# A change to a kernel

A Trainium2 kernel in raw Bass. Each change is traced through the code before it is run; then its result is given, and at the end why.

## The inputs

From the reference program:

~~~python
kernel_name = 'mk_vit_tower_d1_tok_img512_r4_1c4fde'
~~~

The reference program's inputs, by name, type and shape:

~~~text
x: float32 [8, 512, 64, 2]
L0_tok_w1: float32 [64, 8]
L0_tok_w2: float32 [64, 8]
L0_tok_w3: float32 [64, 64]
L0_tok_w4: float32 [64, 8]
L0_tok_w5: float32 [64, 8]
L0_tok_w6: float32 [64, 64]
L0_tok_w7: float32 [64, 8]
L0_tok_w8: float32 [64, 8]
L0_tok_w9: float32 [64, 64]
L0_tok_w10: float32 [64, 8]
L0_tok_w11: float32 [64, 8]
L0_tok_w12: float32 [64, 64]
L0_tok_alpha: float32 [1]
L0_tok_gamma: float32 [1]
L0_attn_norm_g: float32 [128]
L0_attn_norm_b: float32 [128]
L0_attn_W_in: float32 [256, 128]
L0_attn_W_res: float32 [256, 256]
L0_attn_A: float32 [256]
L0_attn_W_B: float32 [256, 128]
L0_attn_w_delta: float32 [128]
L0_attn_b_delta: float32 []
L0_attn_ro_g: float32 [256]
L0_attn_ro_b: float32 [256]
L0_attn_W_ro: float32 [128, 256]
L0_attn_b_ro: float32 [128]
L0_attn_W_gate: float32 [128, 128]
L0_attn_b_gate: float32 [128]
L0_ffn_Wa: float32 [3, 160, 160]
L0_ffn_ba: float32 [3, 160]
L0_ffn_Ws: float32 [3, 160, 160]
L0_ffn_bs: float32 [3, 160]
~~~

## The kernel

This version passes the check below. Parts that the changes do not touch are left out, as marked.

~~~python
from contextlib import ExitStack
import numpy as np
import concourse.bass as bass
from concourse import mybir
F32 = mybir.dt.float32
F16 = mybir.dt.float16
BF16 = mybir.dt.bfloat16
I32 = mybir.dt.int32
ALU = mybir.AluOpType
ACT = mybir.ActivationFunctionType
AX_X = mybir.AxisListType.X
B, L, C = 8, 512, 64
D = C // 8
P = 128
NA = 4
NQ = L // P
NT = NQ * B
H = 256
NH = H // P
STEPS = 16
BODIES = L // STEPS
SB = STEPS * B
AHEAD = 9
ROW = P // NA
STACK = 3
# ... lines 26 to 30 left out
COLS_AT = GATE_AT + P + 1
MATS = COLS_AT + 3 * NH + 3
ROWS = H + 2 * P + 3
REGIONS = 4
# ... lines 35 to 41 left out
def build(nc, x, w_wall, w_mats, w_rows, out):
    ctx = ExitStack()
    with ctx:
        def sb(name, shape, dt=F32):
            return ctx.enter_context(nc.sbuf_tensor(name, shape, dt))
        def sem(name):
            return ctx.enter_context(nc.semaphore(name))
        ident = sb("ident", [P, P])
        ident16 = sb("ident16", [P, P], F16)
        ballast = sb("ballast", [P, 512], F16)
# ... lines 52 to 60 left out
        cols = mats[:, COLS_AT + 3 * NH:COLS_AT + 3 * NH + 3]
# ... lines 62 to 77 left out
        ys = sb("ys", [P, NH * B, 1 + L])
        early = ys[:, :, :].rearrange("p n t -> p (n t)")
        x_t = early[:, 0:B * L].rearrange("p (b l) -> p b l", b=B)
        wall_sq = early[:, B * L:B * L + 512]
        rounded = early[:, B * L + 512:B * L + 1024].bitcast(F16).rearrange("p (i l) -> p i l", i=2)
        res_abs = early[:, B * L + 1024:B * L + 1536]
        SSM_LEN = NH * (NQ + 1) * B * P
        keep = sb("keep", [P, SSM_LEN + 2 * P])
        values = keep[:, 0:B * NQ * NA * VW // 2].bitcast(F16).rearrange("p (n a w) -> p n a w", a=NA, w=VW)
        q_stack = keep[:, B * NQ * NA * VW // 2:B * NQ * NA * VW // 2 + B * L // 2].bitcast(F16).rearrange("p (b l) -> p b l", b=B)
# ... lines 88 to 119 left out
        x_hat_t = sb("x_hat_t", [P, P])
# ... lines 121 to 123 left out
        xn = sb("xn", [P, B, 1 + L])
# ... lines 125 to 135 left out
        keep_row = sb("keep_row", [P, P])
# ... lines 137 to 146 left out
        ssm = keep[:, 0:SSM_LEN].rearrange("p (m q n) -> p m q n", m=NH, q=NQ + 1)
# ... lines 148 to 151 left out
        r_sq = k32[:, 1280:1280 + H].rearrange("p (m n) -> p m n", m=NH)
        PS = ctx.enter_context(nc.psum_tensor("PS", [P, 8, 512], F32))
        PRE = [PS[:, i, :].rearrange("p (r m t b) -> p r m t b", r=REGIONS, m=NH, b=B) for i in range(2)]
        X = [PS[:, 2 + a, :] for a in range(NA)]
        TURNED16 = X[0].bitcast(F16)[:, 0:P]
        OUT = PS[:, 6, 0:NA * PV].rearrange("p (a w) -> p a w", a=NA)
# ... lines 158 to 164 stand in the diff
        x_loaded = [sem(f"x_loaded_{b}") for b in range(B)]
        const_ready = sem("const_ready")
        ballast_ready = sem("ballast_ready")
        bounds_turned = sem("bounds_turned")
        bounds_spread = sem("bounds_spread")
        bounds_taken = sem("bounds_taken")
# ... lines 171 to 202 left out
        prob_lo_ready = sem("prob_lo_ready")
        pv_done = sem("pv_done")
        o_ready = sem("o_ready")
        inv_ready = sem("inv_ready")
        coef_ready = sem("coef_ready")
        h_ready = sem("h_ready")
# ... lines 209 to 215 stand in the diff
        hat_turned = sem("hat_turned")
        hat_copied = sem("hat_copied")
        xn_ready = sem("xn_ready")
        gated = sem("gated")
        gate_raw = sem("gate_raw")
        gate_ready = sem("gate_ready")
# ... lines 222 to 228 left out
        sigma_ready = sem("sigma_ready")
# ... lines 230 to 264 left out
        FREE, TWO_FREE, FOUR_FREE, EIGHT_FREE, ROWS_FREE = 1, 2, 4, 8, NH * B
# ... lines 266 to 269 left out
        def tiles_at(work, p, newest):
            for lag in range(3):
                j = newest - lag
                if 0 <= j < NT:
                    work(p + STEPS * lag, j)
# ... lines 275 to 277 left out
        def hat_slot(p, j):
            if j % REGIONS < REGIONS - 1:
                return p
            return {23: 22, 24: 23, 25: 24, 27: 25, 28: 27, 29: 27, 31: 29, 33: 32, 36: 35}[p]
        def over_border(j):
            return j >= AHEAD and (j - AHEAD) % REGIONS == REGIONS - 1
        def half_q(c):
            return c // 2
        FIRST_DECAY = NT - AHEAD + 1
        FIRST_READ = FIRST_DECAY + 1
# ... lines 288 to 293 left out
        FED_EARLY = STEPS - 4
# ... lines 295 to 321 left out
        def _(sp):
# ... lines 323 to 326 left out
            sp.wait_ge(h_ready, NT)
# ... lines 328 to 350 left out
        def _(pool):
# ... lines 352 to 358 left out
            pool.sem_inc(sigma_ready, ROWS_FREE)
# ... lines 360 to 365 left out
            g.affine_select(out=ident[:, :], in_=ident[:, :], compare_op=ALU.not_equal, fill=1.0, base=0,
                            pattern=[[-1, P]], channel_multiplier=1).then_inc(const_ready, 1)
            pool.wait_ge(const_ready, 1)
            g.tensor_copy(ident16[:, :], ident[:, :]).then_inc(const_ready, 1)
# ... lines 370 to 373 left out
            g.memset(xn[:, :, 0:1], 0.0)
            g.memset(keep_row[:, :], KEEP)
# ... lines 376 to 378 left out
            g.memset(values[:, :, :, C:PV], 1.0).then_inc(const_ready, 1)
# ... lines 380 to 392 left out
            def gate_scale(j):
                pool.wait_ge(norm_ready, j + 1)
                if j > 1:
                    pool.wait_ge(gate_raw, j - 1)
# ... lines 397 to 399 left out
            def work(p, j):
                i = j + p // STEPS - AHEAD
                if p == hat_slot(25, j):
                    pool.wait_ge(lo_ready, i * STEPS + p % STEPS + 2)
                    norm_root(j)
                if p == hat_slot(28, j):
                    pool.wait_ge(lo_ready, i * STEPS + p % STEPS + 2)
# ... lines 407 to 421 left out
            for j in range(AHEAD - 1):
# ... lines 423 to 426 left out
            for i in range(FIRST_DECAY):
                for p in range(STEPS):
                    tiles_at(work, p, i + AHEAD)
# ... lines 430 to 473 left out
            pool.wait_ge(h_ready, NT)
            pool.wait_ge(gate_scaled, NT)
            pool.wait_ge(k_cols_free, 1)
            for t in range(STEPS):
                body_readouts(readout, t, FIRST_READ)
            for i in range(FIRST_READ + 1, BODIES):
                for t in range(STEPS):
# ... lines 481 to 483 left out
        def _(act):
            a_ = nc.scalar
# ... lines 486 to 488 left out
            def square(b):
                act.wait_ge(x_loaded[b], 16)
                a_.activation(h_all[:, b * NQ:b * NQ + NQ, :].rearrange("p n c -> p (n c)"), x_t[:, b, :], ACT.Square, accum_out=energy[:, b:b + 1]).then_inc(squared, 1)
            def evacuate(b, k):
# ... lines 493 to 495 left out
                if k < 2:
                    if b > 0:
                        act.wait_ge(stacked, n - 3)
                    a_.activation(rounded[:, k, :], PS[:, n % 2, :], ACT.Identity, scale=sign_s[:, k, b:b + 1],
                                  bias=k_bias[:, b:b + 1] if k else 0.0).then_inc(rounded_ready, 1)
                else:
                    if n == 2:
                        act.wait_ge(const_ready, 3)
                    v1 = values[:, b * NQ + 2 * (k - 2):b * NQ + 2 * (k - 2) + 2, :, 0:C].rearrange("p n a c -> p (n a) c")
                    a_.activation(v1, PS[:, n % 2, :].rearrange("p (a c) -> p a c", c=C), ACT.Identity, scale=s_col[:, b:b + 1]
# ... lines 506 to 510 left out
            def weights_of(j, a):
# ... lines 512 to 515 left out
                a_.activation(prob[:, a, :], X[a], ACT.Exp, scale=e_of[j % B])
            def high_part(j, a):
                if j > 0:
                    act.wait_ge(pv_done, (j - 1) * NA + a + 1)
                a_.activation(prob_hi[:, a, :], X[a], ACT.Exp, scale=e_of[j % B]).then_inc(prob_ready, 1)
            def heads(j):
                act.wait_ge(coef_ready, j + 1)
# ... lines 523 to 528 stand in the diff
            def gate_half(j):
                act.wait_ge(gate_ready, j + 1)
                a_.activation(gate_all[:, j, :], gate_all[:, j, :], ACT.Identity, scale=0.5, bias=half_col[:, :]).then_inc(gate_scaled, 1)
            def work(p, j):
                a = of_a(p, 8, 2)
                if a is not None:
                    weights_of(j, a)
# ... lines 536 to 540 left out
                if p == (30 if j == NT - 1 else hat_slot(33, j)) and j >= AHEAD - 1:
                    gate_tanh(j)
                if p == (31 if j == NT - 1 else hat_slot(36, j)) and j >= AHEAD - 1:
                    gate_half(j)
            def scan(t, i, r):
                act.wait_ge(pre_ready, i * STEPS + (t + 1))
                pre = PRE[t % 2][:, r, :, t // 2, :]
                a_.activation(y16[:, :].rearrange("p (m b) -> p m b", m=NH), pre, ACT.Tanh, scale=back).then_inc(y16_ready, 1)
                a_.activation(ys[:, :, bass.ds(i * STEPS + (1 + t), 1)].rearrange("p (m b) o -> p m (b o)", m=NH), pre,
                              ACT.Tanh, scale=back).then_inc(acted, 1)
                a_.activation(kp[:, :].rearrange("p (m b) -> p m b", m=NH), pre, ACT.Copy, scale=keep_scale
# ... lines 552 to 561 left out
            for j in range(AHEAD - 1):
# ... lines 563 to 565 left out
                if j == 0:
                    evacuate(1, 0)
                high_part(j, 1)
                if j == 0:
                    evacuate(1, 1)
                weights_of(j, 2)
                if j + 1 < B:
# ... lines 573 to 578 stand in the diff
                if j + 1 < B:
                    take_scale(j + 1)
                if j > 0:
                    gate_tanh(j - 1)
                if j + 2 < B:
                    evacuate(j + 2, 0)
                    evacuate(j + 2, 1)
                heads(j)
            for p in range(8, STEPS):
                work(p, AHEAD - 1)
                if p == 13:
                    gate_tanh(AHEAD - 2)
# ... lines 591 to 595 left out
            for i in range(FIRST_DECAY):
                for t in range(STEPS):
                    scan(t, i, i % REGIONS)
                    if t == 5 and i < AHEAD - 1:
                        gate_half(i)
                    if (t, i) == (7, 17):
                        act.wait_ge(sp_first, 4)
                        a_.activation(sp_tmp[:, 0, 0:FULL], sp_tmp[:, 0, 0:FULL], ACT.Exp, scale=-1.0).then_inc(sp_first_ready, 1)
                    tiles_at(work, t, i + AHEAD)
            def decay(n):
                c, m = n // 2, n % 2
                act.wait_ge(spread, 4 * c + 4)
                a_.activation(ssm[:, m, 1 + c // 2, (c % 2) * 4 * P:(c % 2) * 4 * P + 4 * P], PS[:, 2 + c % 4, :], ACT.Exp,
                              scale=a_cols[:, m:m + 1]).then_inc(decayed, 1)
            def readout(u, n, e, active, alone=False):
                def norm(j, s):
# ... lines 612 to 614 left out
                    a_.activation(gate_of(j),
                                  h_of(j), ACT.Identity,
                                  scale=ln_small[:, s, 0:1], bias=ln_small[:, s, 2:3]).then_inc(r_out, 1)
                def gelu(j):
                    act.wait_ge(readout_scaled, j + 1 + TWO_FREE)
                    act.wait_ge(h2_ready, j - 1 + TWO_FREE)
                    a_.activation(r_act[:, e, :, :], r_pre[:, e, :, :], ACT.Gelu).then_inc(r_gelu, 1)
                def mean_of(j, r, e):
                    act.wait_ge(read_piece, j * 4 + 2 * r + 2 + EIGHT_FREE)
                    a_.activation(r_mean[:, e, r:r + 1], PS[:, read_banks(j, e) + r, 3 * P:3 * P + 1], ACT.Copy).then_inc(r_mean_ready, 1)
                def spread_of(j, r, e):
# ... lines 626 to 628 left out
                    pairs = PS[:, read_banks(j, e) + r, 0:NH * P].rearrange("p (m n) -> p m n", m=NH)
                    a_.activation(r_sq, pairs, ACT.Square, bias=r_mean[:, e, r:r + 1], accum_out=r_ss[:, e, r:r + 1]
# ... lines 631 to 643 left out
            a_.activation(sp_tmp[:, 0, FULL:NT], sp_tmp[:, 0, FULL:NT], ACT.Exp, scale=-1.0).then_inc(sp_ready, 1)
            act.wait_ge(pv_done, NA * NT)
            for t in range(STEPS):
                scan(t, FIRST_DECAY, FIRST_DECAY % REGIONS)
# ... lines 648 to 650 left out
            for i in range(FIRST_READ, BODIES):
                for t in range(STEPS):
                    scan(t, i, i % REGIONS)
                    if i == FIRST_READ and t < 2:
                        decay(STEPS - 2 + t)
# ... lines 656 to 660 left out
        def _(dve):
# ... lines 662 to 667 left out
            def patterns():
                v.memset(ballast[:, :], 0.0).then_inc(ballast_ready, 1)
                dve.wait_ge(const_ready, 1)
                at = ident[:, :].rearrange("p (a r) -> p a r", a=NA)
                for k, (row, size) in enumerate(((STACK + 2 * D, D), (STACK + D, D), (0, STACK - 1), (STACK - 1, 1))):
                    v.reduce_sum(picked[:, k, :], at[:, :, row:row + size], AX_X)
# ... lines 674 to 677 left out
            def wall_norms():
# ... lines 679 to 685 left out
                seq(v.reduce_max(col_max[:, :], X[0], AX_X))
            def squared_scales(first, last, group):
                dve.wait_ge(energy_summed, group + 1)
                v.tensor_scalar(s_col[:, first:last], MISC[:, first:last], col_max[:, :], 4.0, ALU.mult, ALU.max).then_inc(sc_step, 1)
            def scales(first, last, group):
                size = last - first
                at = slice(first, last)
                dve.wait_ge(sc_root, group + 1)
                seq(v.tensor_scalar(s_col[:, at].bitcast(I32), s_two[:, at].bitcast(I32), 0x7F800000, None, ALU.bitwise_and))
                seq(v.tensor_scalar(s_col[:, at], s_col[:, at], QKV_UP, None, ALU.mult))
                v.reciprocal(inv_s[:, at], s_col[:, at])
                for k in range(2):
                    v.tensor_scalar(sign_s[:, k, at], s_col[:, at], sign[:, k:k + 1], None, ALU.mult)
                    v.tensor_scalar(pick_s[:, k, at], s_col[:, at], pat[:, k:k + 1], None, ALU.mult)
                seq(v.tensor_tensor(s_two[:, at], s_col[:, at], s_col[:, at], ALU.mult))
                seq(v.tensor_scalar(up[:, at], s_two[:, at], SHIFT / SHIFT_UP, UP_MAX, ALU.mult, ALU.min))
                seq(v.tensor_scalar(up[:, at], up[:, at], pat[:, 3:4], None, ALU.mult))
                v.scalar_tensor_tensor(k_bias[:, at], up[:, at], -1.0, shift_pat[:, :].to_broadcast([P, size]), ALU.mult, ALU.add)
                v.scalar_tensor_tensor(e_col[:, at], inv_s[:, at], float(D) ** -0.5, inv_s[:, at], ALU.mult, ALU.mult
                                       ).then_inc(scaled, 1)
            def stack(b, k):
                n_ = b * 4 + k
                dve.wait_ge(rounded_ready, n_ + 1)
                if k < 2:
                    out_, exact = (q_stack, k_stack)[k][:, b, :], pick_s[:, k, b:b + 1]
                    v.scalar_tensor_tensor(out_, PS[:, n_ % 2, :], exact, rounded[:, k, :], ALU.mult, ALU.subtract).then_inc(stacked, 1)
                else:
                    vals = values[:, b * NQ + 2 * (k - 2):b * NQ + 2 * (k - 2) + 2, :, :].rearrange("p n a w -> p (n a) w")
                    v.scalar_tensor_tensor(vals[:, :, PV:VW], PS[:, n_ % 2, :].rearrange("p (a c) -> p a c", c=C), s_col[:, b:b + 1],
# ... lines 715 to 718 left out
            def row_bounds():
                v.tensor_tensor(gate_t[:, P:P + 1], cols[:, 0:1], cols[:, 2:3], ALU.mult)
                v.reduce_max(setup[:, 17:18], ro_tmp[:, :], AX_X)
                seq(v.tensor_scalar(setup[:, 20:22], cols[:, 0:2], -1.0, None, ALU.mult))
                seq(v.tensor_tensor(setup[:, 20:22], setup[:, 20:22], cols[:, 0:2], ALU.max))
                v.scalar_tensor_tensor(setup[:, 18:19], setup[:, 20:21], NORM_MAX, setup[:, 21:22], ALU.mult, ALU.add
                                       ).then_inc(bounds_ready, 1)
                v.tensor_tensor(setup[:, 11:12], cols[:, 1:2], cols[:, 2:3], ALU.mult).then_inc(cvec_ready, 1)
            def all_bounds():
                dve.wait_ge(bounds_turned, 1)
                seq(v.reduce_max(bound_max[0:3, :], X[1][0:3, 0:P], AX_X))
# ... lines 730 to 737 left out
                        v.reciprocal(quarter, quarter).then_inc(inv_a_step, 1)
                if (t, i) == (6, 3):
                    dve.wait_ge(inv_a_step, 5)
                    v.scalar_tensor_tensor(b_t[:, :], b_raw, -1.0, inv_a[:, :], ALU.mult, ALU.mult).then_inc(b_t_ready, 1)
            def readout_gains():
                for m in range(NH):
# ... lines 744 to 756 stand in the diff
                v.tensor_tensor(setup[:, 12:13], SPREAD[:, 3:4], b_delta_col, ALU.add)
                v.tensor_copy(setup[:, 19:22], SPREAD[:, 0:3]).then_inc(bounds_taken, 1)
            def reach_of_sum():
                dve.wait_ge(bounds_taken, 1)
                seq(v.tensor_tensor(setup[:, 22:23], setup[:, 20:21], setup[:, 21:22], ALU.mult))
                seq(v.scalar_tensor_tensor(setup[:, 22:23], setup[:, 22:23], P / H, setup[:, 19:20], ALU.mult, ALU.add))
# ... lines 763 to 788 left out
            def readout_weights():
                dve.wait_ge(projected, 4 * B)
                v.memset(ys[:, :, 0:1], 0.0)
                dve.wait_ge(ro_summed, 1)
                for m in range(NH):
                    v.scalar_tensor_tensor(ro_pair[:, m, 0:P], PS[:, 0, 0:P], -1.0 / H, ro_s[:, m, :], ALU.mult, ALU.add)
                v.tensor_tensor(ro_row[:, :], PS[:, 0, P:2 * P], b_ro_row, ALU.add).then_inc(wt_ready, 1)
            rows4 = shift_rows[:, :].rearrange("p (a r) -> p a r", a=NA)
            shift_hi, shift_lo = (rows4[:, :, n:n + 1].rearrange("p a o -> p (a o)") for n in range(2))
            def top_of(j, a):
                dve.wait_ge(scored, j * NA + a + 1)
                v.reduce_max(top[:, a:a + 1], X[a], AX_X).then_inc(top_ready, 1)
# ... lines 801 to 826 left out
            def head_sums(j):
                dve.wait_ge(o_ready, j + 1)
                for k in range(2):
                    last = v.scalar_tensor_tensor(h_all[:, j, k * C:k * C + C], OUT[:, 2 * k + 1, 0:C], coef[:, 2 * k + 1:2 * k + 2],
                                                  o_mul[:, k, :], ALU.mult, ALU.add)
                last.then_inc(h_ready, 1)
            def moments(j):
                sl = j % 2
                dve.wait_ge(h_ready, j + 1)
# ... lines 836 to 843 left out
            def hat(j):
                sl = j % 2
                dve.wait_ge(norm_ready, j + 1)
                if j > 0:
                    dve.wait_ge(hat_turned, j)
                v.tensor_scalar(x_hat[:, :], h_all[:, j, :], mean_var[:, sl, 0:1], small[:, sl, 2:3], ALU.subtract, ALU.mult
                                ).then_inc(hat_ready, 1)
            def hat_copy(j):
                dve.wait_ge(hat_turned, j + 1)
                if j > 0:
                    dve.wait_ge(gated, j)
                v.tensor_copy(x_hat_t[:, :], MISC[:, 0:P]).then_inc(hat_copied, 1)
            def normed(j):
                b, q = j % B, j // B
                v.tensor_scalar(xn[:, b, 1 + q * P:1 + q * P + P], MISC[:, 0:P], cols[:, 0:1], cols[:, 1:2], ALU.mult, ALU.add).then_inc(xn_ready, 1)
            def difference(j):
                b, q = j % B, j // B
                now, last = (xn[:, b, 1 + q * P - back:1 + q * P - back + P] for back in range(2))
                dst = xd[:, :].rearrange("p (q t b) -> p q t b", q=2, b=B)
                dve.wait_ge(xn_ready, j + 1)
                v.scalar_tensor_tensor(dst[:, q % 2, :, b], last, -KEEP, now, ALU.mult, ALU.add).then_inc(xd_ready, 1)
            def gate_in(j):
                dve.wait_ge(gated, j + 1)
# ... lines 867 to 869 left out
                v.tensor_copy(z_all[:, j:j + 1], MISC[:, P:P + 1])
                v.scalar_tensor_tensor(gate_pre[:, :], MISC[:, 0:P], small[:, j % 2, 4:5], b_gate_row, ALU.mult, ALU.add
                                       ).then_inc(gate_raw, 1)
            def work(p, j):
# ... lines 874 to 893 left out
                if p == hat_slot(29, j):
                    hat_copy(j)
                    normed(j)
                if p == hat_slot(31, j):
                    difference(j)
                    gate_in(j)
            def scan(t, i, r):
                n = i * STEPS + (t + 1)
                dve.wait_ge(acted, n)
                v.tensor_tensor(y_lo[:, :], ys[:, :, bass.ds(i * STEPS + (1 + t), 1)].rearrange("p n o -> p (n o)"), y16[:, :],
                                ALU.subtract).then_inc(lo_ready, 1)
                dve.wait_ge(kp_ready, n + 1)
                if i < FIRST_DECAY:
# ... lines 907 to 912 left out
            def softplus_step(k, cols, step, exp_ready):
                z, small_exp, ratio, square, series = z_all[:, cols], sp_tmp[:, 0, cols], sp_tmp[:, 0, cols], sp_tmp[:, 1, cols], sp_tmp[:, 2, cols]
                if k == 4:
                    dve.wait_ge(exp_ready, 1)
                elif k > 0:
# ... lines 918 to 920 left out
                elif k == 1:
                    one = v.tensor_scalar(square, z, -1.0, None, ALU.mult)
                elif k == 2:
                    one = v.tensor_scalar(delta[:, cols], z, 0.0, None, ALU.max)
                elif k == 3:
                    one = v.tensor_tensor(small_exp, z, square, ALU.max)
                elif k == 4:
                    one = v.tensor_scalar(square, small_exp, 2.0, None, ALU.add)
                elif k == 5:
                    one = v.reciprocal(square, square)
                elif k == 6:
                    one = v.tensor_tensor(ratio, small_exp, square, ALU.mult)
                elif k == 7:
                    one = v.tensor_tensor(square, ratio, ratio, ALU.mult)
                elif k == 8:
                    one = v.tensor_scalar(series, square, 1.0 / 15, None, ALU.mult)
                elif k < 15:
                    one = v.scalar_tensor_tensor(series, series, 1.0 / (2 * (15 - k) + 1), square, ALU.add, ALU.mult)
                elif k == 15:
                    one = v.scalar_tensor_tensor(series, series, 1.0, ratio, ALU.add, ALU.mult)
                else:
                    one = v.scalar_tensor_tensor(delta[:, cols], series, 2.0, delta[:, cols], ALU.mult, ALU.add)
                one.then_inc(step, 1)
            def softplus_first(t, i):
# ... lines 945 to 947 left out
                if (t, i) == (5, 16):
                    dve.wait_ge(gate_raw, FULL)
                if t == 5 and 16 <= i < 22:
                    steps(3 * (i - 16), 3 * (i - 16) + 1)
                if t == (9 if i % REGIONS == REGIONS - 1 else 11) and 16 <= i < 22:
                    steps(3 * (i - 16) + 1, min(17, 3 * (i - 16) + 3))
            def softplus(t, i):
# ... lines 955 to 957 left out
                if (t, i) == (14, FIRST_DECAY - 1):
                    dve.wait_ge(gate_raw, NT)
                    steps(0, 4)
                if (t, i) == (15, FIRST_DECAY - 1):
                    steps(4, 7)
                if i == FIRST_DECAY and t < 3:
# ... lines 964 to 988 stand in the diff
                    half(2 * (i - BODIES + 4) + (t - 7) // 7)
                if i == BODIES - 2 and t % 4 > 1:
                    half(4 + t // 4 * 2 + t % 4 - 2)
                if i == BODIES - 1 and t in (2, 3, 6, 7):
                    half(12 + (2, 3, 6, 7).index(t))
                if i == BODIES - 1 and t in (0, 1, 4, 5):
                    third((0, 1, 4, 5).index(t))
# ... lines 996 to 999 left out
            def last_sums(n, at, size, done):
                m, b = n % NH, n // NH
                dst = sums_last[m].rearrange("p (h k) (s n) -> p h k s n", h=2, s=2)[:, :, b // 2, b % 2, :]
                raw = ys[:, m * B + b, L - P:1 + L]
                first = raw[:, 0:1] if at == 0 else dst[:, (at - 1) // HALF, (at - 1) % HALF:(at - 1) % HALF + 1]
                v.tensor_tensor_scan(dst[:, at // HALF, at % HALF:at % HALF + size], keep_row[:, 0:size], raw[:, 1 + at:1 + at + size], first,
                                     ALU.mult, ALU.add).then_inc(done, 1)
            def half(n):
                dve.wait_ge(sigma_ready, (FULL - B + n // NH) * NH + NH + ROWS_FREE)
                last_sums(n, 0, HALF, sigma_half)
            def third(n):
                dve.wait_ge(sigma_half, n + 1)
                last_sums(n, HALF, THIRD, sigma_third)
            patterns()
            wall_norms()
# ... lines 1015 to 1021 stand in the diff
            all_bounds()
            top_of(0, 0)
            top_of(0, 1)
            squared_scales(1, B, 1)
            top_of(0, 2)
            top_of(0, 3)
# ... lines 1028 to 1035 left out
            for j in range(AHEAD - 1):
# ... lines 1037 to 1040 left out
                if j == 2:
                    reach_of_sum()
                if j == 3:
                    inverse_powers()
                if j == 4:
                    readout_gains()
                if j == 5:
# ... lines 1048 to 1061 stand in the diff
                if j == 3:
                    carry_scales()
                if j == 4:
                    weights_high()
                if j == 5:
                    weights_low()
                if j == 6:
# ... lines 1069 to 1081 left out
            hat(AHEAD - 2)
            hat_copy(AHEAD - 2)
            normed(AHEAD - 2)
            difference(AHEAD - 2)
            readout_weights()
            gate_in(AHEAD - 2)
            for a in range(NA - 1):
                low_part(AHEAD - 1, a)
            for i in range(FIRST_DECAY):
                for t in range(STEPS):
                    scan(t, i, i % REGIONS)
                    if t != 6:
                        sigma(t, i)
                    tiles_at(work, t, i + AHEAD)
# ... lines 1096 to 1100 left out
            def scale_reads(j, r, e):
                dve.wait_ge(r_dev_ready, j + 1 + FREE)
                dve.wait_ge(r_gelu, j - 1 + TWO_FREE)
                return v.scalar_tensor_tensor(r_pre[:, e, r, :], PS[:, read_banks(j, e) + r, 2 * P:3 * P],
                                              r_dev[:, e, r:r + 1], ro_row[:, :], ALU.mult, ALU.add)
            def ssm_row(s, c):
                if half_q(c) == NQ - 1:
                    row = c % 2 * 4 + s % 4
                    pairs = ssm[:, s // 4, NQ, :].rearrange("p (k h s n) -> p k h s n", h=2, s=2, n=HALF)
                    return pairs[:, row // 2, :, row % 2, :]
                return ssm[:, s // 4, half_q(c) + 1, (c % 2) * 4 * P + (s % 4) * P:(c % 2) * 4 * P + (s % 4) * P + P]
            def feed(s, c):
                if s > 0:
                    recur(s - 1, c)
                elif not (isinstance(c, int) and c == 0):
                    recur(7, c - 1)
                feed_scaled(s, c)
            def feed_scaled(s, c):
                dve.wait_ge(ssm_fed, c * 8 + s + 1)
                fed = PS[:, 6 + s % 2, 0:P]
# ... lines 1121 to 1123 left out
            def recur(s, c):
                m, k = s // 4, s % 4
                n = c * 8 + s
                row = ssm_row(s, c)
# ... lines 1128 to 1130 left out
                if half_q(c) == NQ - 1:
                    v.tensor_tensor_scan(row[:, 0, :], row[:, 0, :], PS[:, 6 + s % 2, 0:HALF], first, ALU.mult, ALU.add
                                         ).then_inc(ssm_halved, 1)
                    dve.wait_ge(ssm_halved, n - 8 * 2 * (NQ - 1) + 1)
                    v.tensor_tensor_scan(row[:, 1, :], row[:, 1, :], PS[:, 6 + s % 2, HALF:P], row[:, 0, HALF - 1:HALF], ALU.mult, ALU.add
                                         ).then_inc(ssm_done, 1)
                else:
                    v.tensor_tensor_scan(row, row, PS[:, 6 + s % 2, 0:P], first, ALU.mult, ALU.add).then_inc(ssm_done, 1)
# ... lines 1139 to 1151 left out
            def readout(u, n, e, active, alone=False):
                if 0 in active and alone and u < 2:
                    for row in range(2):
                        n_row = (n - SPLIT) * 4 + u * 2 + row
# ... lines 1156 to 1177 left out
            for t in range(STEPS):
                scan(t, FIRST_DECAY, FIRST_DECAY % REGIONS)
                sigma(t, FIRST_DECAY)
                softplus(t, FIRST_DECAY)
# ... lines 1182 to 1184 left out
            for i in range(FIRST_READ, BODIES):
                for t in range(STEPS):
                    scan(t, i, i % REGIONS)
# ... lines 1188 to 1196 left out
                    elif t % 2 == 1 and f < 8 * 2 * NQ:
# ... lines 1198 to 1201 left out
        def _(pe):
            t_ = nc.tensor
            def project(b, k):
                n = b * 4 + k
                bank = PS[:, n % 2, :]
# ... lines 1207 to 1210 left out
                if k < 2:
                    t_.matmul(bank, wall[:, k * P:k * P + P], x_t[:, b, :], start=True, stop=True).then_inc(projected, 1)
                else:
                    for one in range(2):
                        at = (2 * (k - 2) + one) * P
                        last = t_.matmul(bank[:, one * H:one * H + H], x_t[:, b, at:at + P], wall[:, 2 * P:], start=one == 0, stop=True,
                                         skip_group_check=True)
                    last.then_inc(projected, 1)
            def sum_energy(first, last, group):
                pe.wait_ge(squared, last)
                t_.matmul(MISC[:, first:last], ones[:, :], energy[:, first:last], start=True, stop=True).then_inc(energy_summed, 1)
            def sum_readout():
                pe.wait_ge(ro_scaled, 1)
                pe.wait_ge(stacked, 4 * B)
                for m in range(NH):
                    t_.matmul(PS[:, 0, 0:P], ones[:, :], ro_s[:, m, :], start=m == 0, stop=m == 1, skip_group_check=True)
                for m in range(NH):
                    last = t_.matmul(PS[:, 0, P:2 * P], ro_b_cols[:, m:m + 1].to_broadcast([P, P]), ro_raw[:, m, :], start=False, stop=m == 1,
                                     skip_group_check=True)
                last.then_inc(ro_summed, 1)
            def keep_clock(bank, size=512):
                t_.matmul(bank[:, 0:size], ident16[:, :], ballast[:, 0:size], start=True, stop=True, skip_group_check=True)
            def clock_bank(n, times):
                pe.wait_ge(stacked, 4 * B - 1 + n)
                for one in range(times):
                    keep_clock(PS[:, n, :])
            def rows(a):
                return slice(a * ROW, a * ROW + ROW)
            def score(j, a):
# ... lines 1240 to 1244 left out
                t_.matmul(X[a], q_stack[rows(a), b, q * P:q * P + P], k_stack[rows(a), b, :], start=True, stop=True
                          ).then_inc(scored, 1)
            def turn_shift(j):
                pe.wait_ge(shift_ready, j + 1)
                t_.transpose(TURNED16, shift_rows[:, :], ident16[:, :]).then_inc(shift_turned, 1)
            def turn_scores(j):
                b = j % B
                pe.wait_ge(q_ready, j + 1)
                for k in range(NQ):
                    for a in range(NA):
                        last = t_.matmul(X[a][:, k * P:k * P + P], k_stack[rows(a), b, k * P:k * P + P], q_tile[rows(a), :],
                                         start=k == 0, stop=k == NQ - 1, skip_group_check=True)
                last.then_inc(turned_ready, 1)
            def weigh_high(j, a):
                b = j % B
                pe.wait_ge(prob_ready, j * NA + a + 1)
                if j > 0 and a == 0:
                    pe.wait_ge(h_ready, j)
                if j < B:
                    pe.wait_ge(stacked, b * 4 + 4)
                for k in range(NQ):
                    lhs, vals = prob_hi[:, a, k * P:k * P + P], values[:, b * NQ + k, a, :]
                    t_.matmul(OUT[:, a, :], lhs, vals[:, 0:PV], start=a == 0 and k == 0, stop=False, skip_group_check=True)
                    t_.matmul(OUT[:, a, 0:C], lhs, vals[:, PV:VW], start=False, stop=False, skip_group_check=True)
            def weigh_low(j, a):
                b = j % B
                pe.wait_ge(prob_lo_ready, j * NA + a + 1)
                for k in range(NQ):
                    last = t_.matmul(OUT[:, a, :], prob_lo[:, a, k * P:k * P + P], values[:, b * NQ + k, a, 0:PV], start=False,
                                     stop=a == NA - 1 and k == NQ - 1, skip_group_check=True)
# ... lines 1275 to 1283 stand in the diff
            def gate(j):
                pe.wait_ge(hat_copied, j + 1)
                pe.wait_ge(xn_ready, j + 1)
                t_.matmul(MISC[:, 0:P + 1], x_hat_t[:, :], gate_t, start=True, stop=True).then_inc(gated, 1)
            def work(p, j):
                if p == 1:
                    for a in range(NA):
                        score(j, a)
                if p == 6:
                    turn_shift(j)
# ... lines 1294 to 1300 stand in the diff
                        weigh_low(j, a)
                if p == hat_slot(28, j):
                    turn_hat(j)
                if p == hat_slot(31, j):
                    gate(j)
            def scan(t, i, r):
                n = i * STEPS + (t + 1)
                dst = PRE[t % 2][:, r, :, t // 2, :]
                def spread_out(wts, st):
                    for k in range(NH):
                        for m in range(NH):
                            t_.matmul(dst[:, m, :], wts[:, k, m * P:m * P + P], st[:, k * B:k * B + B], start=False, stop=False,
                                      skip_group_check=True)
                pe.wait_ge(y16_ready, n)
                spread_out(res_hi, y16)
                spread_out(res_lo, y16)
# ... lines 1317 to 1322 stand in the diff
                t_.matmul(dst, carry_id[:, :], kp_lo[:, :].rearrange("p (m b) -> p m b", m=NH), start=False, stop=True,
                          skip_group_check=True).then_inc(pre_ready, 1)
            def fill(m, par, i, r, regions=2):
                src = xd[:, :].rearrange("p (i t two b) -> p i two t b", i=2 * B, two=2, b=B)
                first = i % (2 * B)
                t_.matmul(PRE[par][:, r:r + regions, m, :, :], in_t[:, m * P:m * P + P], src[:, first:first + regions, par, :, :],
                          start=r == 0 and m == 0, stop=True, skip_group_check=True)
            def fills(t, i, r):
                if r == REGIONS - 1 and t == 15 and i < BODIES - 1:
                    fill(0, 0, i + 1, 0, 1)
                    fill(1, 0, i + 1, 0, 1)
                elif r < 2 and t in (4, 5, 8, 9):
# ... lines 1335 to 1341 left out
            def turn_bounds():
                pe.wait_ge(bounds_ready, 1)
                t_.matmul(X[1][0:3, 0:P], setup[:, 16:19], ident[:, :], start=True, stop=True).then_inc(bounds_turned, 1)
            def spread_bounds():
                pe.wait_ge(amax_ready, 1)
                pe.wait_ge(cvec_ready, 1)
                t_.matmul(SPREAD[:, 0:3], ones[0:3, :], bound_diag[0:3, :], start=True, stop=True, skip_group_check=True)
                t_.matmul(SPREAD[:, 3:4], ones[:, :], setup[:, 11:12], start=False, stop=True, skip_group_check=True
                          ).then_inc(bounds_spread, 1)
            def pad(at, size):
                t_.matmul(at[:, 0:size], ident16[:, :], ballast[:, 0:size], start=False, stop=True, skip_group_check=True)
# ... lines 1353 to 1381 stand in the diff
                    pad(X[0], 430)
                    pad(X[0], 430)
            pe.wait_ge(const_ready, 2)
            pe.wait_ge(ballast_ready, 1)
            for n in range(7):
                keep_clock(X[2])
            pe.wait_ge(walls_squared, 1)
            t_.matmul(X[0], ones[:, :], wall_sq, start=True, stop=True).then_inc(walls_summed, 1)
# ... lines 1390 to 1392 left out
            for n in range(4):
                keep_clock(X[2])
            turn_bounds()
            for n in range(4):
                keep_clock(X[2])
            score(0, 0)
            spread_bounds()
# ... lines 1400 to 1406 stand in the diff
            turn_shift(0)
            for j in range(AHEAD - 1):
                turn_scores(j)
                if j == 0:
                    for n in range(4):
                        keep_clock(MISC, 256)
                    project(1, 0)
                    project(1, 1)
                    for n in range(8):
                        keep_clock(MISC, 256)
                if j + 1 < B:
                    project(j + 1, 2)
                if j == AHEAD - 2:
                    sum_readout()
                if j > 0:
                    pe.wait_ge(gate_raw, j - 1)
                    for n in range(4):
                        keep_clock(MISC, 256)
# ... lines 1425 to 1451 left out
                if j > 0:
                    pe.wait_ge(gate_raw, j)
                    for n in range(2):
                        keep_clock(MISC, 256)
            turn_scores(AHEAD - 1)
            for n in range(4):
                keep_clock(PS[:, 1, :])
            turn_hat(AHEAD - 2)
            for n in range(3):
                keep_clock(PS[:, 1, :])
            weigh_high(AHEAD - 1, 0)
            gate(AHEAD - 2)
            for n in range(4):
                keep_clock(PS[:, 1, :])
            weigh_high(AHEAD - 1, 1)
            for n in range(4):
                keep_clock(PS[:, 1, :])
            weigh_high(AHEAD - 1, 2)
# ... lines 1470 to 1473 left out
            for i in range(FIRST_DECAY):
                for t in range(STEPS):
                    if t == 15 and i % REGIONS == REGIONS - 1:
                        pe.wait_ge(xd_ready, min(i + AHEAD, NT))
                    scan_body(t, i, i % REGIONS)
                    pads(t, i)
                    tiles_at(work, t, i + AHEAD)
            def feed(s, c):
                m, k = s // 4, s % 4
                pe.wait_ge(ssm_done, c * 8 + (s - 1) + EIGHT_FREE)
                t_.matmul(PS[:, 6 + s % 2, 0:P], b_t[:, m * P:m * P + P],
                          xn[:, (c % 2) * 4 + k, 1 + half_q(c) * P:1 + half_q(c) * P + P],
                          start=True, stop=True).then_inc(ssm_fed, 1)
            def spread_delta(n):
# ... lines 1488 to 1490 left out
                dst = PS[:, 2 + c % 4, (n % 4) * P:(n % 4) * P + P]
                if n >= FULL:
                    dst = PS[:, 2 + c % 4, :].rearrange("p (k h s n) -> p k h s n", h=2, s=2, n=HALF)[:, n % 4 // 2, :, n % 2, :]
                t_.matmul(dst, delta[:, n:n + 1].to_broadcast([P, P]), ident[:, :],
                          start=True, stop=True).then_inc(spread, 1)
            def read_one(r, m, j, e):
                bank = PS[:, read_banks(j, e) + r, :]
                if j < FULL:
                    src = ys[:, m * B + j % B, 1 + (j // B) * P:1 + (j // B) * P + P] if r == 0 else ssm[:, m, j // B + 1, (j % B) * P:(j % B) * P + P]
                else:
                    at = last_quarter(j)
                    src = sums_last[m][:, j - FULL, :] if r == 0 else ssm[:, m, NQ, at:at + P]
                if m == 0:
                    t_.transpose(bank[:, 0:P], src, ident[:, :])
                one = t_.matmul(bank[:, NH * P:NH * P + P + 1], src, ro_pair[:, m, :], start=m == 0, stop=m == NH - 1, skip_group_check=True)
                if m == 1:
                    one = t_.transpose(bank[:, P:2 * P], src, ident[:, :])
                one.then_inc(read_piece, 1)
            def readout(u, n, e, active, alone=False):
                if 1 in active and u == 0:
                    read_one(1, 1, n - 1, 1 - e)
                if 0 in active and u == 1:
                    if n < FULL:
                        pe.wait_ge(sigma_ready, NH * n + NH + ROWS_FREE)
                    elif n < SPLIT:
# ... lines 1516 to 1520 left out
                    elif alone and n == IN_SCAN + 1:
# ... lines 1522 to 1524 left out
                    if alone or n < 4 or n >= FULL:
                        keep_clock(PS[:, read_banks(n, e), :])
# ... lines 1527 to 1529 left out
                if 0 in active and u == 3:
                    pe.wait_ge(ssm_done, fed_for(n) + EIGHT_FREE)
                    if alone or n < 4 or n >= FULL:
                        keep_clock(PS[:, read_banks(n, e) + 1, :])
# ... lines 1534 to 1538 left out
            for t in range(STEPS):
                scan_body(t, FIRST_DECAY, FIRST_DECAY % REGIONS)
# ... lines 1541 to 1546 left out
            for i in range(FIRST_READ, BODIES):
                for t in range(STEPS):
                    scan_body(t, i, i % REGIONS)
                    if i == FIRST_READ and t == 0:
                        pe.wait_ge(decayed, 12)
                    if i == FIRST_READ and t == 2:
                        for n in range(2):
                            keep_clock(PS[:, 3, :])
# ... lines 1555 to 1561 left out
def pack(inputs):
    get = lambda name: np.asarray(inputs[name])
    wall = np.zeros((P, 2 * P + NA * C), np.float32)
    for a, (q, k, v) in enumerate(((0, 0, 0), (0, 1, 1), (1, 1, 1), (1, 0, 0))):
        w_q, w_k, w_v = (get(f"L0_tok_w{3 * a + n + 1}") for n in range(3))
        for g in range(3):
            at = a * ROW + STACK + g * D
            wall[q * C:q * C + C, at:at + D] = w_q
            wall[k * C:k * C + C, P + at:P + at + D] = w_k
# ... lines 1571 to 1575 left out
    mats = np.concatenate([by_rows(attn("W_res").T), attn("W_in").T, attn("W_B").T, by_rows(attn("W_ro").T), attn("W_gate").T,
                           np.zeros((P, 1), np.float32), halves("A"), halves("ro_g"), halves("ro_b"),
# ... lines 1578 to 1593 left out
~~~

## The check

Each version is built for the chip and then run in the instruction-level simulator with its race detector on. The run must end, and the outputs must be finite and agree with the reference within bounds. A version can fail by a data race, a semaphore race, a deadlock, NaN or inf, wrong values, a read of memory that it has not written, or a refusal by the build. The simulator fills memory that was never written with NaN and refuses most reads of bytes that still belong to an earlier tile.

## Change 1, to the kernel above

~~~diff
--- before.py
+++ after.py
@@ -158,7 +158,6 @@
         SPARE = PS[:, 6, NA * PV:512]
         MISC = PS[:, 7, :]
         SPREAD = MISC[:, 288:292]
-        KEPT = MISC[:, 512 - P:512]
         wall_loaded = sem("wall_loaded")
         mats_loaded = sem("mats_loaded")
         rows_loaded = sem("rows_loaded")
@@ -209,7 +208,6 @@
         stat_a = sem("stat_a")
         stat_a_done = sem("stat_a_done")
         stat_ready = sem("stat_ready")
-        keep_placed = sem("keep_placed")
         norm_ready = sem("norm_ready")
         gscale_ready = sem("gscale_ready")
         hat_ready = sem("hat_ready")
@@ -523,6 +521,14 @@
                 for k in range(2):
                     last = a_.activation(o_mul[:, k, :], OUT[:, 2 * k, 0:C], ACT.Copy, scale=coef[:, 2 * k:2 * k + 1])
                 last.then_inc(o_ready, 1)
+            def hat_taken(j):
+                b, q = j % B, j // B
+                act.wait_ge(hat_turned, j + 1)
+                if j > 0:
+                    act.wait_ge(gated, j)
+                a_.activation(x_hat_t[:, :], MISC[:, 0:P], ACT.Copy).then_inc(hat_copied, 1)
+                a_.activation(xn[:, b, 1 + q * P:1 + q * P + P], MISC[:, 0:P], ACT.Identity, scale=cols[:, 0:1], bias=cols[:, 1:2]
+                              ).then_inc(xn_ready, 1)
             def gate_tanh(j):
                 act.wait_ge(gate_raw, j + 1)
                 a_.activation(gate_all[:, j, :], gate_pre[:, :], ACT.Tanh, scale=0.5).then_inc(gate_ready, 1)
@@ -573,6 +579,8 @@
                     evacuate(j + 1, 2)
                 high_part(j, 2)
                 weights_of(j, 3)
+                if j > 0:
+                    hat_taken(j - 1)
                 if j + 1 < B:
                     evacuate(j + 1, 3)
                 high_part(j, 3)
@@ -744,13 +752,11 @@
                     last = v.tensor_scalar(ro_s[:, m, :], ro_raw[:, m, :], ro_g_cols[:, m:m + 1], float(H) ** 0.5, ALU.mult, ALU.mult)
                 last.then_inc(ro_scaled, 1)
             def first_states():
+                dve.wait_ge(const_ready, 3)
                 v.memset(y16[:, :], 0.0).then_inc(y16_ready, 1)
                 v.memset(y_lo[:, :], 0.0).then_inc(lo_ready, 1)
                 v.memset(kp[:, :], 0.0).then_inc(kp_ready, 1)
                 v.memset(kp_lo[:, :], 0.0).then_inc(kp_lo_ready, 1)
-            def place_keep():
-                dve.wait_ge(const_ready, 3)
-                v.tensor_copy(KEPT, keep_row[:, :]).then_inc(keep_placed, 1)
             def take_bounds():
                 dve.wait_ge(bounds_spread, 1)
                 dve.wait_ge(rows_loaded, 16)
@@ -964,25 +970,25 @@
                     steps(7 + 3 * t, 10 + 3 * t)
                 if (t, i) == (3, FIRST_DECAY):
                     steps(16, 17)
-            def sigma_row(m, j, at, size, done, keep=keep_row):
+            def sigma_row(m, j, at, size, done):
                 col = tile_q(j) * P + at
                 row = ys[:, bass.ds(m * B + j % B, 1), bass.ds(col + 1, size)].rearrange("p o n -> p (o n)")
-                v.tensor_tensor_scan(row, keep[:, 0:size], row, ys[:, bass.ds(m * B + j % B, 1), bass.ds(col, 1)]
+                v.tensor_tensor_scan(row, keep_row[:, 0:size], row, ys[:, bass.ds(m * B + j % B, 1), bass.ds(col, 1)]
                                      .rearrange("p o n -> p (o n)"), ALU.mult, ALU.add).then_inc(done, 1)
             def sigma(t, i):
-                def rows_of(j, m, keep):
+                def rows_of(j, m):
                     if m == 0:
                         dve.wait_ge(sigma_ready, (j - B) * NH + NH + ROWS_FREE)
-                    sigma_row(m, j, 0, P, sigma_ready, keep)
+                    sigma_row(m, j, 0, P, sigma_ready)
                 sums_at = (8, 15) if i % REGIONS == REGIONS - 1 else (6, 9)
                 if B <= i < FIRST_DECAY and t in sums_at:
-                    rows_of(i - B, sums_at.index(t), KEPT)
+                    rows_of(i - B, sums_at.index(t))
                 late = (2, 6, 10)
                 if i == FIRST_DECAY and t == 1:
-                    rows_of(STEPS, 0, keep_row)
+                    rows_of(STEPS, 0)
                 if FIRST_READ <= i < FIRST_READ + 5 and t in late:
                     n = 1 + 3 * (i - FIRST_READ) + late.index(t)
-                    rows_of(STEPS + n // NH, n % NH, keep_row)
+                    rows_of(STEPS + n // NH, n % NH)
                 if i == BODIES - 4 and t == 7:
                     dve.wait_ge(halves_moved, 16 * 8)
                 if i in (BODIES - 4, BODIES - 3) and t in (7, 14):
@@ -1015,7 +1021,6 @@
             squared_scales(0, 1, 0)
             in_magnitudes()
             scales(0, 1, 0)
-            place_keep()
             row_bounds()
             stack(0, 0)
             stack(0, 1)
@@ -1048,14 +1053,11 @@
                     first_states()
                 top_of(j + 1, 0)
                 top_of(j + 1, 1)
-                if j > 0:
-                    hat_copy(j - 1)
-                    normed(j - 1)
-                    difference(j - 1)
                 if j + 1 < B:
                     stack(j + 1, 2)
                 top_of(j + 1, 2)
                 if j > 0:
+                    difference(j - 1)
                     gate_in(j - 1)
                 if j == 2:
                     powers_of_two()
@@ -1275,9 +1277,6 @@
                 last.then_inc(pv_done, 1)
             def turn_hat(j):
                 pe.wait_ge(hat_ready, j + 1)
-                pe.wait_ge(keep_placed, 1)
-                if j >= AHEAD + B - 1:
-                    pe.wait_ge(sigma_ready, (j - AHEAD - B + 1) * NH + (1 if j % REGIONS == REGIONS - 1 else NH) + ROWS_FREE)
                 if j > 0:
                     pe.wait_ge(gate_raw, j)
                 t_.transpose(MISC[:, 0:P], x_hat[:, :], ident[:, :]).then_inc(hat_turned, 1)
@@ -1294,7 +1293,7 @@
                 if p == 7:
                     turn_scores(j)
                 for a in range(NA):
-                    if p == ((11, 13, 18, 18) if over_border(j) else (11, 13, 15, 18))[a]:
+                    if p == ((12, 14, 18, 18) if over_border(j) else (12, 14, 15, 18) if j < AHEAD else (11, 13, 16, 18))[a]:
                         weigh_high(j, a)
                 for a in range(NA):
                     if p == ((17, 19, 19, 20) if over_border(j) else (16, 16, 19, 19))[a]:
@@ -1317,6 +1316,9 @@
                 pe.wait_ge(kp_ready, n)
                 t_.matmul(dst, carry_id_top[:, :], kp_hi, start=False, stop=False,
                           skip_group_check=True)
+                zeros = 112 if i < FIRST_DECAY else 0
+                if zeros:
+                    t_.matmul(PS[:, t % 2, 0:zeros], ident16[:, :], ballast[:, 0:zeros], start=False, stop=False, skip_group_check=True)
                 pe.wait_ge(lo_ready, n)
                 spread_out(res_hi, y_lo)
                 pe.wait_ge(kp_lo_ready, n)
@@ -1353,29 +1355,35 @@
             def pads(t, i):
                 j = i + AHEAD
                 tile, early, fill_at = j < NT, j <= NT, i % REGIONS < 2 and t in (4, 5, 8, 9)
-                if t in (0, 2, 3):
-                    if early and (t == 3 or i % REGIONS > 0):
+                border, behind = i % REGIONS == REGIONS - 1, i % REGIONS == 0
+                if t in (2, 3):
+                    if early and (t == 3 or not behind):
                         pad(SPARE, 240)
                         pad(SPARE, 220)
                 elif t == 1:
-                    if early and not tile:
+                    if early and not behind:
                         pe.wait_ge(prob_ready, j * NA)
-                        pad(X[0], 360)
-                elif t in (4, 5, 6, 7):
-                    if tile and t < 7 and (t > 4 or i % REGIONS > 0):
+                        pad(X[0], 180 if tile else 360)
+                elif t in (4, 5, 6):
+                    if tile:
                         pe.wait_ge(top_ready, j * NA + 2)
-                        pad(X[1], 440)
-                        if t == 6 or t < 6 and not fill_at:
+                        pad(X[1], 240 if t == 4 and behind else 440)
+                        if t == 6 or not fill_at:
                             pad(X[1], 500)
+                elif t == 7:
+                    if tile:
+                        pad(X[1], 150)
                 elif t in (8, 9, 10):
                     if early:
-                        pe.wait_ge(h_ready, j)
+                        pe.wait_ge(gate_raw, j - 1)
                         for n in range(2 if fill_at else 4):
-                            pad(SPARE, 245)
-                elif tile and t < 15:
+                            pad(MISC, 245)
+                elif tile and t > 10 and (t < 15 or not border):
                     pe.wait_ge(prob_ready, j * NA + 1)
                     pad(X[0], 440)
-                    if t == 14:
+                    if t == (11 if border else 12):
+                        pad(X[0], 240)
+                    if t == 14 and not border:
                         pad(X[0], 440)
                 if early and not tile and (4 <= t <= 7 or t >= 11):
                     pe.wait_ge(prob_ready, NT * NA)
@@ -1400,7 +1408,6 @@
             for a in range(1, NA):
                 score(0, a)
             project(0, 2)
-            pe.wait_ge(keep_placed, 1)
             sum_energy(1, B, 1)
             project(0, 3)
             pe.wait_ge(const_ready, 3)
~~~

### Trace

1. The hunks in order:
   - The view `KEPT` (bank 7, columns 384:512) and the semaphore `keep_placed` go.
   - `hat_taken(j)` is new on ScalarE. It reads `MISC[:, 0:P]`, writes `x_hat_t` and `xn`, and increments `hat_copied` and `xn_ready`. It is called after `weights_of(j, 3)`.
   - `place_keep` goes, and its wait `const_ready >= 3` moves to `first_states`.
   - `sigma` takes `keep_row` (SBUF) everywhere.
   - VectorE loses `hat_copy`/`normed` in the early loop, and `difference` moves after `top_of(j + 1, 2)`.
   - `turn_hat` loses the `keep_placed` and `sigma_ready` waits.
   - The `weigh_high` slots change.
   - `scan` on PE gains a 112-column matmul of zeros into bank `t % 2`.
   - `pads` changes columns, banks (X[0], X[1], SPARE to MISC) and waits.
   - The tail loses PE's `keep_placed` wait.

2. keep_row. Pool writes it with `g.memset(keep_row[:, :], KEEP)`, ahead of the values memset that brings `const_ready` to 3. The first reader is now `sigma` at i = 8. VectorE has by then run `first_states` (j = 5) with `dve.wait_ge(const_ready, 3)`. The operand is SBUF fp32 [P, 128], legal for VectorE.

3. Does anything between `scales(0,1,0)` and j = 5 need the old early wait? `difference(0)` at j = 1 reads `xn[:, 0, 0:P]`, whose column 0 Pool clears. VectorE waits `xn_ready >= 1`, which ScalarE raises after `evacuate(0, 2)` waited `const_ready >= 3`, so the memset is ordered. `stack(0,2)` likewise waits for `rounded_ready` from that evacuation. `row_bounds` touches `setup` and `cols`, and no printed Pool memset of either exists. Lines 370 to 378 are partly left out, so no fault is shown there.

4. Removed PE waits. `sum_energy(1, B, 1)` writes `MISC[:, 1:8]`. Can VectorE still be reading `MISC[:, 0:1]` in `squared_scales(0, 1, 0)`? PE runs `score(0, 0)` first, which consumes `q_stack` and `k_stack` written by `stack(0, 0)` and `stack(0, 1)`. Those follow the scales on VectorE and use their results, so the read is over. `KEPT` no longer needs protection. The `sigma_ready` wait in `turn_hat` kept the transpose away from VectorE's reads of bank 7 in `sigma`; those reads now go to SBUF, so no partner is left.

5. `hat_taken`, trips j = 1, 4, 7 (tiles 0, 3, 6).
   - Tile 0: it waits `hat_turned >= 1`. Tile 3: `hat_turned >= 4`, `gated >= 3`. Tile 6: 7 and 6.
   - The write to `x_hat_t` is behind the previous `gate` matmul through `gated`.
   - `turn_hat(j)` waits `gate_raw >= j`, so `gate_in(j-1)` has left bank 7 before ScalarE reads it.
   - `gate(j)` writes MISC only after `hat_copied >= j+1` and `xn_ready >= j+1`, each raised by the reading instruction itself. `gate_in(j)` waits `gated`. ScalarE and VectorE therefore do not meet in the bank.
   - `cols` arrived before `row_bounds`, which precedes `hat_ready` and hence `hat_turned`.

6. Two engines now increment `hat_copied` and `xn_ready`. ScalarE gives 1 to 7, VectorE's `hat_copy(7)`/`normed(7)` give 8. VectorE first waits `hat_turned >= 8`. That transpose needs `gate_raw >= 7`, hence `gated >= 7`, hence both counts at 7. Values 1 to 7 have one source, later ones the other, all chained. `difference(7)` waits 8 on its own queue.

7. Deadlock in the early loop. `stack(j+1, 2)` needs `evacuate(j+1, 2)`, which ScalarE issues before `hat_taken`. `difference(j-1)` then needs `hat_taken(j-1)`, which needs PE's `turn_hat(j-1)`. A cycle would follow if PE placed something dependent on `high_part(j, 3)` before that transpose. Lines 1425 to 1451 are left out. The printed tail has `turn_hat(AHEAD - 2)` before `weigh_high(AHEAD - 1, 0)`, which suggests no such order. No cycle appears in printed lines.

8. `weigh_high` slots. Ordinary tiles: highs 11, 13, 16, 18, lows 16, 16, 19, 19. At 16 the high loop stands before the low loop, so high 2 precedes lows 0 and 1. Low 2 at 19 follows. Border: highs 12, 14, 18, 18, lows 17, 19, 19, 20. Tile 8, the only one below AHEAD here, has head 2 at 15. The group starts at a = 0, k = 0 in each, and heads have disjoint columns. No high moves earlier than before, so no `prob_ready` wait tightens.

9. Zeros in `scan`. The columns 0:112 of bank `t % 2` are region 0 (m = 0: 0:64, m = 1: 64:112). Could this wipe a prefill? The Trainium skill's PSUM page says a matmul without `first_mm` adds where the bit is set and overwrites where it is clear. A filled column has its bit set, so 0 is added. If a fill of m = 0 has cleared the m = 1 bits and m = 1 is not yet filled, zero is written and the later fill adds onto zero, the same value. Readers: dst is in this very bank and earlier matmuls of the same scan already write it, after `y16_ready` and `kp_ready`. `ballast` is zero and `ballast_ready` was waited. Both operands are fp16 and the output is fp32 in one bank.

10. Pads on MISC, t = 8, 9, 10, `gate_raw >= j - 1`.
   - i = 0: j = 9, needs 8, given by `gate_in(7)` before the loop.
   - i = 10: j = 19, needs 18; tile 17's `gate_in` is at p = 31, body 9, t = 15.
   - i = 23: j = 32, needs 31; tile 30, body 22.
   - Next use of bank 7 is `turn_hat(j-1)` at p = 28 or 27, so t = 12 or 11, later on PE's own queue. Its VectorE readers are later still. The 245 columns were covered by `keep_clock(MISC, 256)`, so they hold written data. The `h_ready` wait lost here is still in `weigh_high` for a = 0.

11. Pads on X.
   - t = 1 waits `prob_ready >= j*NA`, so all ScalarE reads of tile j-1 in X[0] are over. `score(j, 3)` at the same p must have X[3] free, the same condition, so no new hang. `score` then overwrites with start.
   - t = 4 to 7 on X[1]: `top_ready >= j*NA + 2` is waited at t = 4 for every tile, and t = 7 inherits it. `turn_scores` at p = 7 comes after the pad. Body 0 is like bodies 1 and 2, which waited at t = 4 already.
   - t = 11 to 15 on X[0]: `prob_ready >= j*NA + 1` means `high_part(j, 0)` has finished.
   - SPARE at t = 2, 3 is unchanged, and t = 0 is dropped.

12. Weighing. No fault follows from the printed lines. The riskiest new access is ScalarE's read of MISC in `hat_taken`, closed by `act.wait_ge(hat_turned, j + 1)` together with PE's `gate_raw` and `xn_ready` waits. The residual risk is a cycle or a missing Pool ordering in omitted lines. The version is expected to pass.

Verdict before the run: it passes the check (chance of passing: 80 in 100).

### Result

The version passed the check. It also gave the right result on a Trainium2 chip.

## Why change 1 passed

A near version deadlocked:

~~~text
DeadlockException: Deadlock detected!
simulate(): machine quiescent with 64 timeline(s) still parked — deadlock:
  core 0 I-10701: parked on SemWait { wait: SyncWait { sync_type: semaphore, id: 147, ant_name: Some("prob_ready"), wait_mode: sem_ge_imm, wait_value: Some(37), wait_reg: None }, receive_overhead_ns: 29 }
  core 0 I-10
~~~

From that version to this one:

~~~diff
--- before.py
+++ after.py
@@ -1379,5 +1379,5 @@
                         for n in range(2 if fill_at else 4):
                             pad(MISC, 245)
-                elif tile and (t < 15 or not border):
+                elif tile and t > 10 and (t < 15 or not border):
                     pe.wait_ge(prob_ready, j * NA + 1)
                     pad(X[0], 440)
~~~

The near version broke in `pads` at t = 0. The change takes 0 out of `if t in (0, 2, 3)`, so t = 0 falls through every branch to the last `elif`. There `t > 10` keeps it out.

The near version has `elif tile and (t < 15 or not border)`, which is true at t = 0. For i = 0, j = 0 + 9 = 9, and PE waits for `prob_ready` at 9 * 4 + 1 = 37, the wait value in the message. That count needs `high_part(9, 0)` on ScalarE, which needs the scores of tile 9. PE issues `score(j, a)` for that tile only at `p == 1`, in the next step, and `pads(t, i)` stands before `tiles_at` in each step. PE is thus stopped in front of the instruction that would release it, and the other engines park behind it. That instruction I-10701 is this PE wait is likely; the message names no engine.

In the kernel before the change the branch `t in (0, 2, 3)` caught t = 0 and held no wait. With `t > 10`, the same wait first comes at t = 11, ten steps after the scores. The deciding rule comes from the code: a wait ahead of its own producer on one in-order queue never ends.

The trace in hindsight. The forecast was right, but no step tested the place where the near version broke. Step 11 says only "t = 0 is dropped", which is true of the SPARE pads; it never asks which branch t = 0 now reaches or quotes `t > 10`. Its "t = 11 to 15 on X[0]" is false for border bodies: `t < 15 or not border` stops them at 14. Step 1 places PE's lost `keep_placed` wait in "the tail", but it stands in PE's opening code, before `sum_energy(1, B, 1)` and ahead of the loops.

The counts in steps 5, 6 and 10 hold when recounted. Step 4 rests on `score`'s omitted waits, as does step 11's "the same condition"; step 7 rests on omitted loop lines. The result settles the doubts about a cycle or a missing Pool ordering for the checker, and the chip run gave the right result.

To carry over. When a change removes a loop index from one branch of an if/elif chain, find the branch that index now falls into, and check that any wait there is not placed before the same engine's instruction that leads to its increment.
